# A change to a kernel

A Trainium2 kernel in raw Bass. Each change is traced through the code before it is run; then its result is given, and at the end why.

## The inputs

The reference program's inputs, by name, type and shape:

~~~text
L0_attn_a_x: float32 [2, 2048, 256]
L0_attn_a_Wq: float32 [256, 1024]
L0_attn_a_Wk: float32 [256, 1024]
L0_attn_a_Wv: float32 [256, 1024]
L0_attn_a_Wo: float32 [1024, 256]
L0_attn_a_bo: float32 [256]
L0_attn_b_W_q: float32 [256, 256]
L0_attn_b_W_k: float32 [256, 256]
L0_attn_b_W_v: float32 [256, 256]
L0_attn_b_W_o: float32 [256, 256]
L0_attn_b_log_c: float32 []
L0_attn_b_beta: float32 []
L0_attn_b_attention_bias: float32 []
L0_ffn_W_lin: float32 [256, 256]
L0_ffn_b_lin: float32 [256]
L0_ffn_gate_w: float32 [8, 256]
L0_ffn_left: float32 [8, 256, 4]
L0_ffn_right: float32 [8, 4, 256]
~~~

## The kernel

This version passes the check below. Parts that the changes do not touch are left out, as marked.

~~~python
from contextlib import ExitStack
import concourse.bass as bass
from concourse import mybir
F32 = mybir.dt.float32
F32R = mybir.dt.float32r
BF16 = mybir.dt.bfloat16
U32 = mybir.dt.uint32
ALU = mybir.AluOpType
ACT = mybir.ActivationFunctionType
AX = mybir.AxisListType
P = 128
BATCH, SEQ, D = 2, 2048, 256
TB = SEQ // P
NT = BATCH * TB
KC = D // P
LN_EPS = 1e-5
BANK = 512
# ... lines 18 to 52 left out
def stage_ln_stats(nc, env, name):
    with ExitStack() as ctx:
        stats = ctx.enter_context(nc.sbuf_tensor(f"{name}_stats", [P, NT, 6], F32))
        tmp = ctx.enter_context(nc.sbuf_tensor(f"{name}_tmp", [P, 4, NT], F32))
        stats_done = env.ctx.enter_context(nc.semaphore(f"{name}_stats_done"))
        step = env.ctx.enter_context(nc.semaphore(f"{name}_step"))
        var_done = env.ctx.enter_context(nc.semaphore(f"{name}_var_done"))
        std_done = env.ctx.enter_context(nc.semaphore(f"{name}_std_done"))
# ... lines 61 to 82 left out
        def _(act):
            act.wait_ge(var_done, 1)
            nc.scalar.activation(tmp[:, 1, :], tmp[:, 0, :], ACT.Sqrt, bias=env.ln_eps[:, 0:1],
                                 scale=1.0 / D).then_inc(std_done, 1)
E, R = 8, 4
NB_OUT = D + E + E * R
def stage_ffn(nc, env, name, w_cat, right_aug, out=None):
# ... lines 90 to 92 left out
    with ExitStack() as ctx:
        def sb(n, shape, dt=F32):
            return ctx.enter_context(nc.sbuf_tensor(f"{name}_{n}", shape, dt))
        def sem(n):
            return env.ctx.enter_context(nc.semaphore(f"{name}_{n}"))
# ... lines 98 to 100 left out
        xn = sb("xn", [P, 4, D])
        xnT = sb("xnT", [P, 4, D])
        raw = sb("raw", [P, NT, E + ER])
        prob, rest, hit, first, second = (sb(n, [P, NT, E]) for n in ("prob", "rest", "hit", "first", "second"))
# ... lines 105 to 110 left out
        step, shifted, exp_done, tl_done = sem("step"), sem("shifted"), sem("exp_done"), sem("tl_done")
# ... lines 112 to 152 left out
        def _(dve):
# ... lines 154 to 158 left out
            def base(t, j, first_quad, last_quad):
# ... lines 160 to 162 left out
                nc.vector.tensor_tensor(tiles_of_X(t), ps_joint(j, 0, D), tiles_of_X(t), ALU.add).then_inc(base_added, 1)
# ... lines 164 to 169 left out
            def then(ins):
                done[0] += 1
                ins.then_inc(step, 1)
                dve.wait_ge(step, done[0])
# ... lines 174 to 180 left out
            nc.vector.tensor_tensor(prob[:, :, :], logits, of_row(0), ALU.subtract).then_inc(shifted, 1)
# ... lines 182 to 202 left out
            def add(q0, first_pair):
                for j in range(2):
                    for h in range(2):
# ... lines 206 to 208 left out
                        nc.vector.tensor_tensor(xt, ps_lora(j, h), xt, ALU.add).then_inc(x_added, 1)
# ... lines 210 to 212 left out
        def _(act):
            nc.scalar.preload_act_table_set("exp_and_others")
            def transposed(t, j, first_quad=False):
# ... lines 216 to 218 left out
                nc.scalar.activation(xnT[:, j, :], ps_xT(j), ACT.Copy).then_inc(xT_copied, 1)
# ... lines 220 to 229 left out
            nc.scalar.activation(prob[:, :, :], prob[:, :, :], ACT.Exp).then_inc(exp_done, 1)
# ... lines 231 to 284 left out
IB = 256
NIB = SEQ // IB
SCALE = DH ** -0.5
NEG = -1e30
def stage_attn_a(nc, env, wqk, wv, wo, bo, slopes):
# ... lines 290 to 310 left out
    with ExitStack() as ctx:
        def sb(n, shape, dt=F32):
            return ctx.enter_context(nc.sbuf_tensor(f"a_{n}", shape, dt))
        def sem(n):
            return env.ctx.enter_context(nc.semaphore(f"a_{n}"))
        xnT = sb("xnT", [P, KC, SEQ])
        wqk_sb = sb("wqk", [P, 2, 2, KC, 2, DH])
        wv_sb = sb("wv", [P, KC, 2 * DH])
        wo_sb = sb("wo", [P, D])
# ... lines 320 to 322 left out
        bias = sb("bias", [P, 2, SEQ])
# ... lines 324 to 329 left out
        xn = srow[:, 0, 0:4 * D].rearrange("p (j d) -> p j d", d=D)
# ... lines 331 to 337 left out
        oT = sb("oT", [P, 2, IB])
# ... lines 339 to 343 left out
        scores_done, max_done, nmax_done = sem("scores_done"), sem("max_done"), sem("nmax_done")
        exp_done, zinv_done, zrep_done = sem("exp_done"), sem("zinv_done"), sem("zrep_done")
        probT_done, act_evac, dve_evac = sem("probT_done"), sem("act_evac"), sem("dve_evac")
        zT_done, zT_copied, av_done, oT_done = sem("zT_done"), sem("zT_copied"), sem("av_done"), sem("oT_done")
        op_done, x_added = sem("op_done"), sem("x_added")
        passed = sem("passed")
# ... lines 350 to 355 left out
        def evacuate(eng, copy, u, g, dve_side):
            h, it = u % 2, u // 2
            il = it % 2
            for i, (a, z) in enumerate(evacs[u]):
# ... lines 360 to 362 left out
                eng.wait_ge(probT_done, g * NEV + e + 1)
                if it % 2 == 0 and i == 0 or (it % 2 == 0 and count(on_dve, e) == count(on_dve, evac0[u]) and dve_side):
                    if it >= 2:
                        eng.wait_ge(av_done, g * NIB + it // 2)
                    else:
                        eng.wait_ge(av_done, g * NIB)
# ... lines 369 to 371 left out
        def _(sp):
            sp.dma_start(bo_sb[:, :], bo.to_broadcast([P, D])).then_inc(consts, 16)
            sp.dma_start(slope_sb[:, :], slopes.to_broadcast([P, HA])).then_inc(consts, 16)
            with sp.Fori(0, BATCH) as b:
                with sp.Fori(0, PAIRS) as hp:
                    g = b * PAIRS + hp
                    sp.wait_ge(proj_done, g * NPROJ)
# ... lines 379 to 383 left out
                    sp.dma_start(wv_sb[:, :, :], wv[bass.ds(hp, 1)].rearrange("a p c d -> p (a c) d")).then_inc(w_loaded, 16)
                    sp.wait_ge(op_done, g * NIB)
                    sp.dma_start(wo_sb[:, :], wo[bass.ds(hp, 1)].rearrange("a p d -> p (a d)")).then_inc(wo_loaded, 16)
# ... lines 387 to 395 left out
        def _(dve):
            dve.wait_ge(consts, 32)
            dve.wait_ge(iota_done, 1)
            with dve.Fori(0, BATCH) as b:
                with dve.Fori(0, TB // 4) as quad:
                    for j in range(4):
# ... lines 402 to 404 left out
                        nc.vector.tensor_scalar(xn[:, j, :], xt, env.mean[:, bass.ds(t, 1)],
                                                env.rstd[:, bass.ds(t, 1)], ALU.subtract, ALU.mult).then_inc(xn_done, 1)
                    for j in range(4):
# ... lines 408 to 410 left out
                        nc.vector.tensor_tensor(xt, xt, bo_sb[:, :], ALU.add).then_inc(x_added, 1)
                with dve.Fori(0, PAIRS) as hp:
# ... lines 413 to 418 left out
                    for v in range(NQK):
# ... lines 420 to 423 left out
                        if t == 0:
                            nc.vector.tensor_tensor(q_st[DH:P, h, cols], ps[DH:P, :], q_st[DH:P, h, cols].bitcast(F32),
                                                    ALU.subtract).then_inc(lo_done, 1)
                        else:
                            nc.vector.tensor_tensor(k_lo[:, h, cols], ps, k_hi[:, h, cols].bitcast(F32),
                                                    ALU.subtract).then_inc(lo_done, 1)
                    dve.wait_ge(bias_done, (g + 1) * 2)
                    for s in range(STEPS):
                        u = s
                        if u < UNITS:
# ... lines 434 to 438 left out
                            for i, (a, z) in enumerate(chunks[u]):
                                dve.wait_ge(scores_done, g * NCH + chunk0[u] + i + 1)
                                dve.sem_inc(passed, 1)
                                nc.vector.tensor_tensor_reduce(
                                    out=srow[:, row, a:z], in0=ps_scores(chunk0[u] + i, z - a), in1=bias[:, h, a:z],
                                    scale=1.0, scalar=-3e38, op0=ALU.add, op1=ALU.max,
# ... lines 445 to 462 left out
                        for ib in range(NIB):
                            if av_step[ib] + 1 == s:
                                dve.wait_ge(av_done, g * NIB + ib + 1)
# ... lines 466 to 472 left out
                            if op_step[ib] + 1 == s:
# ... lines 474 to 476 left out
                                nc.vector.tensor_tensor(xt, bank(6), xt, ALU.add).then_inc(x_added, 1)
# ... lines 478 to 481 left out
        def _(act):
            nc.scalar.preload_act_table_set("exp_and_others")
            with act.Fori(0, BATCH) as b:
# ... lines 485 to 490 left out
                with act.Fori(0, PAIRS) as hp:
                    g = b * PAIRS + hp
                    act.wait_ge(av_done, g * NIB)
# ... lines 494 to 497 left out
                    act.wait_ge(scores_done, g * NCH)
# ... lines 499 to 504 left out
                    for s in range(STEPS):
                        if 0 <= s - 1 < UNITS:
# ... lines 507 to 509 left out
                            nc.scalar.activation(srow[:, u % ROWS, 0:n], srow[:, u % ROWS, 0:n], ACT.Exp,
                                                 bias=nmax[:, u:u + 1], scale=SCALE,
                                                 accum_out=zsum[:, u:u + 1]).then_inc(exp_done, 1)
                        for ib in range(NIB):
                            if av_step[ib] == s:
                                act.wait_ge(av_done, g * NIB + ib + 1)
                                act.wait_ge(oT_done, g * NIB + ib)
                                nc.scalar.activation(zT[:, :], bank(6, IB, BANK), ACT.Copy).then_inc(zT_copied, 1)
# ... lines 518 to 520 left out
        def _(pe):
            pe.wait_ge(mask_done, 2)
            with pe.Fori(0, BATCH) as b:
                with pe.Fori(0, TB // 4) as quad:
                    pe.wait_ge(xT_copied, (b * (TB // 4) + quad) * KC)
# ... lines 526 to 531 left out
                pe.wait_ge(xT_copied, (b + 1) * (TB // 4) * KC)
                pe.sem_inc(passed, 1)
                with pe.Fori(0, PAIRS) as hp:
# ... lines 535 to 557 left out
                    def scores(u):
                        it, h = u // 2, u % 2
                        rows = slice(it * P, (it + 1) * P)
                        for i, (a, z) in enumerate(chunks[u]):
# ... lines 562 to 574 left out
                            last.then_inc(scores_done, 1)
# ... lines 576 to 592 left out
                    def product_with_v(ib):
# ... lines 594 to 609 left out
                        last.then_inc(av_done, 1)
# ... lines 611 to 626 left out
                                out_projection(ib)
                        if 0 <= s - LAG < UNITS:
                            transposes(s - LAG)
HB, DB = 16, 16
GUARD = 1e-5
# ... lines 632 to 664 stand in the diff
        v_aug = sb("v_aug", [P, 2, TB, 32])
        cap = sb("cap", [P, 2, TB])
        aug = sb("aug", [P, 2, TB, AUG])
        stack = sb("stack", [P, 2, TB, SPLITS, AUG], BF16)
        arr = sb("arr", [P, 4, TB * HB])
        o_sb = sb("o_sb", [P, BANK])
# ... lines 671 to 684 stand in the diff
        block = ctx.enter_context(nc.Block())
        def bank(i, a=0, b=BANK):
            return env.psum[:, i * BANK + a:i * BANK + b]
        def half_ps(j):
            return env.psum[:, j * 2 * BANK:(j + 1) * 2 * BANK]
# ... lines 690 to 743 stand in the diff
            def of(i):
                return arr[:, i, :].rearrange("p (t h) -> p t h", h=HB)[:, :, bass.ds(h, 1)]
# ... lines 746 to 751 stand in the diff
            step(engine.tensor_copy(cap[:, j, :].unsqueeze(2), of(CAP_K)))
# ... lines 753 to 784 stand in the diff
            with sp.Fori(0, BATCH) as b:
                sp.wait_ge(S["x_added"], b * TB)
                sp.dma_start(w_in, w_qkv.rearrange("(c p) n -> p c n", p=P)).then_inc(S["w_loaded"], 16)
                xs = x_scratch.rearrange("(t p) d -> p t d", p=P)
                for q in range(4):
                    ts = slice(q * NT // 4, (q + 1) * NT // 4)
                    sp.dma_start(xs[:, ts, :], env.X[:, ts, :]).then_inc(S["x_saved"], 16)
                sp.wait_ge(S["raT_copied"], b + 1)
# ... lines 793 to 798 stand in the diff
                        sp.wait_ge(S["scores_read"], (g - 1) * 2 * NCHK)
                    else:
                        sp.wait_ge(S["scores_read"], b * HB * 2 * NCHK)
                    src = ra_scratch[bass.ds(b, 1)].rearrange("a (t h) k -> (a h) t k", h=HB)[bass.ds(h, 1)]
# ... lines 803 to 812 stand in the diff
                for q in range(4):
                    ts = slice(q * NT // 4, (q + 1) * NT // 4)
                    sp.dma_start(env.X[:, ts, :], xs[:, ts, :]).then_inc(S["x_back"], 16)
                sp.wait_ge(S["x_back"], (b + 1) * 64)
                sp.sem_inc(S["passed"], 1)
        @block.gpsimd
        def _(pool):
            count = [0]
            nc.gpsimd.memset(v_aug[:, :, :, :], 0.0).then_inc(S["zeroed"], 1)
            pool.wait_ge(S["zeroed"], 1)
# ... lines 823 to 838 stand in the diff
            def link(ins):
                n_chain[0] += 1
                ins.then_inc(S["chain"], 1)
                dve.wait_ge(S["chain"], n_chain[0])
# ... lines 843 to 845 left out
            link(nc.vector.memset(col(MINUS1), -1.0))
# ... lines 847 to 850 left out
            link(nc.vector.tensor_scalar(col(T, 2), col(T + 2, 2), 1.0, -1.0, ALU.add, ALU.add))
# ... lines 852 to 884 left out
            with dve.Fori(0, BATCH) as b:
                base[0], base[1] = b * FACTORS + n0, 0
                dve.wait_ge(S["x_added"], b * TB)
                def normalize(t):
                    if t >= 4:
                        dve.wait_ge(S["xT_done"], b * TB + t - 3)
                    nc.vector.tensor_scalar(xn[:, t % 4, :], env.X[:, bass.ds(b * TB + t, 1), :].rearrange("p a d -> p (a d)"),
                                            env.mean[:, bass.ds(b * TB + t, 1)], env.rstd[:, bass.ds(b * TB + t, 1)],
                                            ALU.subtract, ALU.mult).then_inc(S["xn_done"], 1)
# ... lines 894 to 907 left out
                nc.vector.tensor_scalar(tmp[:, 2, :], tmp[:, 2, :], col(SC), 1e-30, ALU.mult, ALU.max).then_inc(S["x_all"], 1)
# ... lines 909 to 914 left out
                chained(nc.vector.tensor_scalar(x2, n2, col(NEG_C), 1.0, ALU.mult, ALU.add))
                chained(nc.vector.tensor_scalar(x2, x2, FLOOR, None, ALU.max))
                nc.vector.tensor_scalar(arr[:, CAP_K, :], x2[:, 1, :], 1.0 / GUARD, None, ALU.mult)
                chained(nc.vector.reciprocal(tmp[:, 7, :], x2[:, 1, :]))
                nc.vector.reciprocal(ons[:, 2, :], x2[:, 0, :]).then_inc(S["ra_done"], 1)
                chained(nc.vector.tensor_scalar(arr[:, E_K, :], tmp[:, 7, :], col(C2), None, ALU.mult))
                nc.vector.tensor_tensor(arr[:, EN_K, :], n2[:, 1, :], arr[:, E_K, :], ALU.mult)
                chained(nc.vector.tensor_tensor(f2[:, 1, :], f2[:, 1, :], arr[:, E_K, :], ALU.mult))
                chained(nc.vector.tensor_scalar(f2[:, 1, :], f2[:, 1, :], -2.0, None, ALU.mult))
                chained(nc.vector.reciprocal(tmp[:, 2, :], tmp[:, 2, :]))
                chained(nc.vector.tensor_scalar(tmp[:, 2, :], tmp[:, 2, :], col(XMAX), 1.0, ALU.mult, ALU.min))
                for i, f in enumerate((3, 4, 2)):
# ... lines 927 to 946 stand in the diff
                    dve.wait_ge(S["grpT_done"], g * 4 + i + 1)
                    dst = (qT, kT)[i // 2][:, j, (i % 2) * 1024:(i % 2 + 1) * 1024]
                    nc.vector.tensor_copy(dst, bank(6 + (i + 1) % 2).bitcast(BF16)[0:KST, :]).then_inc(S["grp_copied"], 1)
                def out_copy(g):
                    dve.wait_ge(S["av_done"], av((g + 1) * NCHK))
                    dve.wait_ge(S["oT_done"], g)
                    nc.vector.tensor_copy(o_sb[:, :], out_bank(g_par)).then_inc(S["o_copied"], 1)
                def out_scale(g, h):
# ... lines 955 to 957 left out
                    nc.vector.reciprocal(z.unsqueeze(3), o[:, :, :, DB:DB + 1]).then_inc(S["arr_freed"], 1)
                    dve.wait_ge(S["arr_freed"], g + 1)
                    for i in range(4):
                        dst = t3(tok[:, 0, 4 * i:4 * i + 4, :])[:, :, bass.ds(h, 1), :].rearrange("p t a d -> p t (a d)")
                        last = nc.vector.tensor_tensor(dst, o[:, i, :, 0:DB],
                                                       z[:, i, :].unsqueeze(2).to_broadcast([P, 4, DB]), ALU.mult)
                        last.then_inc(S["o_done"], 1)
                def out_bank(par):
                    return bank(4 + par)
                for i in range(4):
                    group_copied(b * HB, i, 0)
                dve.wait_ge(S["grp_copied"], b * HB * 4 + 4)
                def head(h, j, first, last):
                    nonlocal g_par
                    g = b * HB + h
                    dve.wait_ge(S[f"ra_loaded{j}"], (g - j) * 8 + 16)
# ... lines 974 to 993 stand in the diff
                    head(i * 2 + 2, 0, False, False)
                head(HB - 1, 1, False, True)
                g = b * HB + HB
                g_par = 1
                out_copy(g - 1)
                out_scale(g - 1, HB - 1)
                dve.wait_ge(S["o_done"], g * 4)
                o_all = tok[:, 0, :, :].rearrange("p t n -> p (t n)")
                dve.wait_ge(S["av_done"], av(g * NCHK))
                nc.vector.tensor_tensor(osq, o_all, o_all, ALU.mult).then_inc(S["osq_done"], 1)
                dve.wait_ge(S["osq_done"], b + 1)
                nc.vector.reduce_sum(ons[:, 0, :], osq.rearrange("p (n d) -> p n d", d=DB), AX.X).then_inc(S["osum_done"], 1)
# ... lines 1006 to 1012 left out
                for t in range(TB):
                    dve.wait_ge(S["out_done"], b * TB + t + 1)
                    dve.wait_ge(S["x_back"], (b + 1) * 64)
                    xt = env.X[:, bass.ds(b * TB + t, 1), :].rearrange("p a d -> p (a d)")
                    nc.vector.tensor_tensor(xt, bank(2 + t % 2, 0, D), xt, ALU.add).then_inc(S["x_added"], 1)
# ... lines 1018 to 1022 left out
        def _(act):
            act.wait_ge(S["gz_done"], 1)
            T = 11
            nc.scalar.activation(col(T + 2, 2), col(T, 2), ACT.Exp).then_inc(S["scal"], 1)
            act.wait_ge(S["scal"], 1)
            nc.scalar.activation(col(T + 4, 2), col(T + 2, 2), ACT.Ln, bias=col(ONE)).then_inc(S["scal"], 1)
            act.wait_ge(S["gz_done"], 2)
            nc.scalar.activation(col(SC), col(C), ACT.Sqrt).then_inc(S["scal"], 1)
            act.wait_ge(S["gz_done"], 3)
            nc.scalar.activation(col(T + 9), col(T + 7), ACT.Ln).then_inc(S["scal"], 1)
            with act.Fori(0, BATCH) as b:
                act.wait_ge(S["x_added"], b * TB)
                for q in range(TB // 4 + 1):
# ... lines 1036 to 1040 left out
                    for t in range(max(4 * q - 4, 0), 4 * q):
                        act.wait_ge(S["proj_done"], b * TB + t + 1)
                        ps = half_ps(t % 2)[:, 0:3 * D]
                        if t >= 2:
                            act.wait_ge(S["nsq_done"], b * TB + t - 1)
                        nc.scalar.activation(sq[:, t % 2, :], ps, ACT.Square).then_inc(S["sq_done"], 1)
                        nc.scalar.activation(tok[:, :, t, :], ps.rearrange("p (a n) -> p a n", a=3), ACT.Copy
                                             ).then_inc(S["tok_copied"], 1)
                act.wait_ge(S["nsq_done"], (b + 1) * TB)
                nc.scalar.activation(tmp[:, 0:3, :], nsq, ACT.Sqrt).then_inc(S["root_all"], 1)
                act.wait_ge(S["x_all"], b + 1)
                nc.scalar.activation(tmp[:, 3:5, :], tmp[:, 0:2, :], ACT.Tanh).then_inc(S["th_all"], 1)
# ... lines 1053 to 1090 stand in the diff
                for t in range(TB):
                    act.wait_ge(S["loT_done"], b * TB + t + 1)
                    if t >= 2:
                        act.wait_ge(S["out_done"], b * TB + t - 1)
# ... lines 1095 to 1101 stand in the diff
                    for t in range(4 * q, 4 * q + 4 if q < TB // 4 else 0):
                        pe.wait_ge(S["xn_done"], b * TB + t + 1)
                        for c in range(KC):
                            last = nc.tensor.transpose(bank(4 + c, t % 4 * P, (t % 4 + 1) * P),
                                                       xn[:, t % 4, c * P:(c + 1) * P], env.ident[:, :])
# ... lines 1107 to 1124 left out
                def group(g, i, j):
                    if i == 0:
                        pe.wait_ge(S["stack_done"], g + 1)
                    pe.wait_ge(S["grp_copied"], g * 4 + max(i - 1, 0))
                    ps = bank(6 + (i + 1) % 2).bitcast(BF16)
                    for t in range(8):
                        src = stack[:, i // 2, (i % 2) * 8 + t, :, :].rearrange("p s d -> p (s d)")
                        last = nc.tensor.transpose(ps[0:KST, t * P:(t + 1) * P], src, env.ident_bf[:, :])
                    last.then_inc(S["grpT_done"], 1)
                def scores(g, k, j, first):
                    for s in range(2):
                        n = g * 2 * NCHK + 2 * k + s
                        if first and k == 0:
                            pe.wait_ge(S["scores_read"], g * 2 * NCHK)
                        elif k > 0:
                            pe.wait_ge(S["scores_read"], n - 1)
                        else:
                            pe.wait_ge(S["scores_read"], g * 2 * NCHK - (1 - s))
                        for i in range(2):
                            cs = slice(s * HALF + i * BANK, s * HALF + (i + 1) * BANK)
# ... lines 1145 to 1203 stand in the diff
                    if t >= 2:
                        pe.wait_ge(S["loT_copied"], b * TB + t - 1)
                    for c in range(KC):
                        last = nc.tensor.transpose(bank(t % 2, c * P, (c + 1) * P), tok[:, 0, t, c * P:(c + 1) * P],
                                                   env.ident[:, :])
                    last.then_inc(S["loT_done"], 1)
                transpose_out(0)
                for t in range(TB):
# ... lines 1212 to 1216 left out
                    for c in range(KC):
                        last = nc.tensor.matmul(bank(2 + t % 2, 0, D), oT[:, t % 2, c * P:(c + 1) * P], wo_sb[:, c, :],
                                                start=(c == 0), stop=(c == KC - 1))
                    last.then_inc(S["out_done"], 1)
                pe.wait_ge(S["x_added"], (b + 1) * TB)
# ... lines 1222 to 1227 stand in the diff
        stage_ln_stats(nc, env, "ln0")
        stage_attn_a(nc, env, wqk, wv, wo, bo, slopes)
# ... lines 1230 to 1236 stand in the diff
    import numpy as np
    import concourse.bacc as _bacc
    from concourse.bass_utils import run_bass_kernel_spmd as _run
    i = {k[3:]: np.asarray(v) for k, v in inputs.items()}
    wqk = np.stack([i[n].reshape(KC, P, HA, DH).transpose(2, 1, 0, 3) for n in ("attn_a_Wq", "attn_a_Wk")], 2)
    base = np.float32((2.0 ** 8) ** (1.0 / HA))
    slopes = (np.float32(1.0) / base ** np.arange(1, HA + 1, dtype=np.float32)).reshape(1, HA)
    arrays = {
        "x": i["attn_a_x"].reshape(BATCH * SEQ, D),
        "wqk": wqk,
        "wv": i["attn_a_Wv"].reshape(KC, P, PAIRS, 2 * DH).transpose(2, 1, 0, 3),
        "wo": i["attn_a_Wo"].reshape(PAIRS, 2 * DH, D),
# ... lines 1249 to 1266 left out
~~~

## The check

Each version is built for the chip and then run in the instruction-level simulator with its race detector on. The run must end, and the outputs must be finite and agree with the reference within bounds. A version can fail by a data race, a semaphore race, a deadlock, NaN or inf, wrong values, a read of memory that it has not written, or a refusal by the build. The simulator fills memory that was never written with NaN and refuses most reads of bytes that still belong to an earlier tile.

## Change 1, to the kernel above

~~~diff
--- before.py
+++ after.py
@@ -632,33 +632,40 @@
 FLOOR = 1e-12
 AUG = DB + 2
 SPLITS = 7
-Q_PARTS, K_PARTS = "hmlhmhl", "hmlmhlh"
+Q_PARTS = {"h": (0, 7, 3), "m": (1, 5, 3), "l": (2, 6, 3)}
+K_PARTS = {"h": (3, 6, 1), "m": (0, 2, 1), "l": (2, 7, 4)}
 KST = SPLITS * AUG
 COLS = SEQ
 NCHK = TB
 HALF = COLS // 2
-A_RING, Y_RING = 4, 8
 BATCHED = 4
-SQUARES = "PDPDPDPDPDPDPDPD"
+SQUARES = "DDPD" * 4
+A_SLOTS = [6, 7, 8, 9, 14, 2] * 2 + [6, 7, 8, 9, 14] * 4
+Y_SLOTS = [10, 11, 12, 13, 15, 16, 17, 18, 3, 4, 5] * 2 + [10, 11, 12, 13, 15, 16, 17, 18, 3, 4]
+AHEAD = 16
+V_LAG = 10
+def reuse(slots):
+    n = len(slots)
+    return [next(d for d in range(1, n + 1) if slots[(i - d) % n] == slots[i]) for i in range(n)]
+A_BACK, Y_BACK = reuse(A_SLOTS), reuse(Y_SLOTS)
 MAX_SHIFT = 80.0
 MAX_DIST = 14.4
-def stage_attn_b(nc, env, w_qkv, w_o, scalars, ra_scratch, x_scratch):
+def stage_attn_b(nc, env, w_qkv, w_o, scalars, ra_scratch, x_scratch, kv_scratch):
     with ExitStack() as ctx:
         def sb(n, shape, dt=F32):
             return ctx.enter_context(nc.sbuf_tensor(f"b_{n}", shape, dt))
         def sem(n):
             return env.ctx.enter_context(nc.semaphore(f"b_{n}"))
-        tok = sb("tok", [P, 3, TB, D])
-        y_ring = sb("y_ring", [P, Y_RING // 2, COLS])
+        tiles = sb("tiles", [P, 15, COLS])
         x_ring = env.X[:, :, :].rearrange("p t d -> p (t d)").rearrange("p (s n) -> p s n", n=COLS)
-        a_ring = sb("a_ring", [P, A_RING, COLS])
-        xnT = y_ring[:, 0:KC, :]
-        xn = y_ring[:, 2, :].rearrange("p (j d) -> p j d", d=D)[:, 0:4, :]
-        w_in = y_ring[:, 3, 0:KC * 3 * D].rearrange("p (c n) -> p c n", c=KC)
-        sq = a_ring[:, 0, 0:2 * 3 * D].rearrange("p (j n) -> p j n", j=2)
-        osq = y_ring[:, 0:2, :].rearrange("p a n -> p (a n)")
-        oT = y_ring[:, 2, 0:2 * D].rearrange("p (j n) -> p j n", j=2)
-        wo_sb = y_ring[:, 3, 0:KC * D].rearrange("p (c n) -> p c n", c=KC)
+        tok = tiles[:, 0:6, :].rearrange("p s n -> p (s n)").rearrange("p (a t d) -> p a t d", a=3, d=D)
+        xnT = tiles[:, 10:10 + KC, :]
+        xn = tiles[:, 12, :].rearrange("p (j d) -> p j d", d=D)[:, 0:4, :]
+        w_in = tiles[:, 13, 0:KC * 3 * D].rearrange("p (c n) -> p c n", c=KC)
+        sq = tiles[:, 6, 0:2 * 3 * D].rearrange("p (j n) -> p j n", j=2)
+        osq = tiles[:, 10:12, :].rearrange("p a n -> p (a n)")
+        oT = tiles[:, 12, 0:2 * D].rearrange("p (j n) -> p j n", j=2)
+        wo_sb = tiles[:, 13, 0:KC * D].rearrange("p (c n) -> p c n", c=KC)
         ra_rep = sb("ra_rep", [P, 2, SEQ])
         qT = sb("qT", [KST, 2, SEQ], BF16)
         kT = sb("kT", [KST, 2, SEQ], BF16)
@@ -671,14 +678,15 @@
         zinv = sb("zinv", [P, TB])
         sc = sb("sc", [P, 24])
         NS_Q, E_K, EN_K, CAP_K = range(4)
-        tmp = a_ring[:, 0, :].rearrange("p (i n) -> p i n", n=TB * HB)
-        nsq = a_ring[:, 1, 0:3 * TB * HB].rearrange("p (i n) -> p i n", n=TB * HB)
-        ons = a_ring[:, 2, 0:3 * TB * HB].rearrange("p (i n) -> p i n", n=TB * HB)
-        raT = a_ring[:, 3, 0:2 * P].rearrange("p (c k) -> p c k", c=2)
+        tmp = tiles[:, 6, :].rearrange("p (i n) -> p i n", n=TB * HB)
+        nsq = tiles[:, 7, 0:3 * TB * HB].rearrange("p (i n) -> p i n", n=TB * HB)
+        ons = tiles[:, 8, 0:3 * TB * HB].rearrange("p (i n) -> p i n", n=TB * HB)
+        raT = tiles[:, 9, 0:2 * P].rearrange("p (c k) -> p c k", c=2)
         names = ("scal_loaded scal chain w_loaded wo_loaded zeroed xn_done xT_done xT_copied proj_done tok_copied "
                  "sq_done nsq_done root_all x_all th_all ra_done raT_done raT_copied ra_stored ra_loaded0 ra_loaded1 "
                  "pool_step stack_done grpT_done grp_copied "
-                 "x_saved x_back v_ready scores_done scores_read a_ready sq_D sq_P root_done sum0 sum1 sum2 sum3 ln_done w_done av_done "
+                 "x_saved x_back tok_done kv_saved k_loaded v_loaded0 v_loaded1 v_ready scores_done scores_read a_ready sq_D sq_P "
+                 "root_done sum0 sum1 sum2 sum3 ln_done w_done av_done "
                  "o_copied oT_done o_done osq_done osum_done oroot_done o_scaled loT_done loT_copied out_done "
                  "x_added gz_done arr_freed passed").split()
         S = {n: sem(n) for n in names}
@@ -690,54 +698,41 @@
         (LOGC, BETA, C, SC, NEG_S, SHIFT, XMAX, ONE, MINUS1, C2, NEG_C) = range(11)
         def col(i, n=1):
             return sc[:, i:i + n]
-        def slot(ring, k):
-            return k % ring
-        def y_slot(k):
-            s = k % Y_RING
-            return y_ring[:, s, :] if s < Y_RING // 2 else x_ring[:, s - Y_RING // 2, :]
+        def a_slot(k, j):
+            return tiles[:, A_SLOTS[j * NCHK + k], :]
+        def y_slot(k, j):
+            s = Y_SLOTS[j * NCHK + k]
+            return tiles[:, s, :] if s < 15 else x_ring[:, s - 15, :]
         def av(n):
-            return n + Y_RING
+            return n + AHEAD
+        def y_free(g, k, j):
+            return av(g * NCHK + k + 1 - Y_BACK[j * NCHK + k])
         def summed(g, k):
-            return S[f"sum{k % A_RING}"], (g * (NCHK // A_RING) + k // A_RING + 1) * 16
-        def slot_free(g, k):
-            return S[f"sum{k % A_RING}"], (g * (NCHK // A_RING) + k // A_RING) * 16
+            return S[f"sum{k % 4}"], (g * (NCHK // 4) + k // 4 + 1) * 16
         def squared(g, k):
             return g * SQUARES.count(SQUARES[k]) + SQUARES[:k].count(SQUARES[k])
-        def square_by(eng, engine, name, g, k):
+        def square_by(eng, engine, name, g, k, j):
             if SQUARES[k] != name:
                 return
             eng.wait_ge(S["a_ready"], g * NCHK + k + 1)
-            eng.wait_ge(S["av_done"], g * NCHK + k + 1)
-            a = a_ring[:, slot(A_RING, k), :]
-            engine.tensor_tensor(y_slot(k), a, a, ALU.mult).then_inc(S["sq_" + name], 1)
-        PREP = 20
-        def square_of(k):
-            return ("square", k)
-        def add_of(k):
-            return ("add", k)
-        EVENTS_AT = {2: [square_of(0), square_of(2)],
-                     5: [add_of(0)], 6: [add_of(1)], 7: [add_of(2), add_of(3)],
-                     9: [square_of(4), square_of(6)],
-                     12: [add_of(4), add_of(5)], 14: [add_of(6), add_of(7)]}
-        EVENTS_LATE = [square_of(8), square_of(10), add_of(8), add_of(9), add_of(10), add_of(11),
-                       square_of(12), square_of(14), add_of(12), add_of(13), add_of(14), add_of(15)]
-        def chunk_work(eng, engine, g, events):
-            for what, k in events:
-                if what == "square":
-                    square_by(eng, engine, "P", g, k)
-                else:
-                    eng.wait_ge(S["root_done"], g * NCHK + k + 1)
-                    eng.sem_inc(S["passed"], 1)
-                    engine.dma_start(y_slot(k), a_ring[:, slot(A_RING, k), :], accum_op=ALU.add
-                                     ).then_inc(S[f"sum{k % A_RING}"], 16)
-        def prep(eng, engine, b, h, j, squares=False):
+            eng.wait_ge(S["av_done"], y_free(g, k, j))
+            a = a_slot(k, j)
+            engine.tensor_tensor(y_slot(k, j), a, a, ALU.mult).then_inc(S["sq_" + name], 1)
+        PREP = 16
+        def squares(eng, engine, g, n, j):
+            for k in range(n * BATCHED, (n + 1) * BATCHED):
+                square_by(eng, engine, "P", g, k, j)
+        def sums(eng, engine, g, n, j):
+            for k in range(n * BATCHED, (n + 1) * BATCHED):
+                eng.wait_ge(S["root_done"], g * NCHK + k + 1)
+                eng.sem_inc(S["passed"], 1)
+                engine.dma_start(y_slot(k, j), a_slot(k, j), accum_op=ALU.add).then_inc(S[f"sum{k % 4}"], 16)
+        def prep(eng, engine, b, h, j, alone):
             g = b * HB + h
             n = [0]
             def step(ins):
                 n[0] += 1
                 ins.then_inc(S["pool_step"], 1)
-                if squares:
-                    chunk_work(eng, engine, g - 1, EVENTS_AT.get(n[0], ()))
             def sync():
                 eng.wait_ge(S["pool_step"], g * PREP + n[0])
                 eng.sem_inc(S["passed"], 1)
@@ -746,6 +741,8 @@
             def toks(i):
                 return tok[:, i, :, :].rearrange("p t (h d) -> p t h d", d=DB)[:, :, bass.ds(h, 1), :].rearrange(
                     "p t a d -> p t (a d)")
+            if not alone:
+                squares(eng, engine, g - 1, 0, 1 - j)
             if not (isinstance(h, int) and h < 2):
                 eng.wait_ge(S["scores_read"], (g - 1) * 2 * NCHK)
                 eng.sem_inc(S["passed"], 1)
@@ -753,32 +750,36 @@
             step(engine.tensor_copy(aug[:, 0, :, 0:DB], toks(0)))
             step(engine.tensor_copy(aug[:, 0, :, DB:DB + 1], of(NS_Q)))
             step(engine.memset(aug[:, 0, :, DB + 1:AUG], 1.0))
-            step(engine.tensor_copy(aug[:, 1, :, 0:DB], toks(1)))
             step(engine.tensor_copy(aug[:, 1, :, DB:DB + 1], of(E_K)))
             step(engine.tensor_copy(aug[:, 1, :, DB + 1:AUG], of(EN_K)))
+            if alone:
+                engine.tensor_copy(aug[:, 1, :, 0:DB], toks(1)).then_inc(S["k_loaded"], 16)
+            eng.wait_ge(S["k_loaded"], (g + 1) * 16)
             sync()
             eng.wait_ge(S["grpT_done"], g * 4)
             eng.sem_inc(S["passed"], 1)
-            a2 = aug[:, :, :, :].rearrange("p a t d -> p (a t) d")
-            s2 = stack[:, :, :, :, :].rearrange("p a t s d -> p (a t) s d")
-            for i in range(3):
-                step(engine.tensor_copy(s2[:, :, i, :], a2))
+            for part in "hml":
+                for i, places in enumerate((Q_PARTS, K_PARTS)):
+                    a, z, d = places[part]
+                    dst = stack[:, i, :, a:z:d, :]
+                    step(engine.tensor_copy(dst, aug[:, i, :, :].unsqueeze(2).to_broadcast(list(dst.shape))))
+                if part == "l":
+                    break
                 sync()
-                if i < 2:
-                    step(engine.tensor_tensor(a2, a2, s2[:, :, i, :], ALU.subtract))
-                    sync()
-            for i, order in enumerate((Q_PARTS, K_PARTS)):
-                for n_s in range(3, SPLITS):
-                    step(engine.tensor_copy(stack[:, i, :, n_s, :], stack[:, i, :, "hml".index(order[n_s]), :]))
+                for i, places in enumerate((Q_PARTS, K_PARTS)):
+                    step(engine.tensor_tensor(aug[:, i, :, :], aug[:, i, :, :], stack[:, i, :, places[part][0], :],
+                                              ALU.subtract))
+                sync()
             sync()
             assert n[0] == PREP, n[0]
             eng.sem_inc(S["stack_done"], 1)
-            if squares:
-                chunk_work(eng, engine, g - 1, EVENTS_LATE)
-            if not (isinstance(h, int) and h < 2):
-                eng.wait_ge(S["av_done"], av((g - 1) * NCHK))
-                eng.sem_inc(S["passed"], 1)
-            engine.tensor_copy(v_aug[:, j, :, 0:DB], toks(2)).then_inc(S["v_ready"], 1)
+            if alone:
+                engine.tensor_copy(v_aug[:, j, :, 0:DB], toks(2)).then_inc(S["v_ready"], 1)
+                return
+            for i in range(NCHK // BATCHED):
+                if i:
+                    squares(eng, engine, g - 1, i, 1 - j)
+                sums(eng, engine, g - 1, i, 1 - j)
         @block.sync
         def _(sp):
             sp.dma_start(sc[:, LOGC:BETA + 1], scalars.to_broadcast([P, 2])).then_inc(S["scal_loaded"], 16)
@@ -793,6 +794,22 @@
                 sp.dma_start(ra_scratch[bass.ds(b, 1)].rearrange("a (c p) k -> p (a c) k", p=P), raT
                              ).then_inc(S["ra_stored"], 16)
                 sp.wait_ge(S["ra_stored"], (b + 1) * 16)
+                kv = kv_scratch[bass.ds(b, 1)].rearrange("b a p (t d) -> p (b a) t d", d=D)
+                sp.wait_ge(S["tok_done"], b + 1)
+                for i in range(2):
+                    sp.dma_start(kv[:, i, :, :], tok[:, 1 + i, :, :]).then_inc(S["kv_saved"], 16)
+                sp.wait_ge(S["kv_saved"], (b + 1) * 32)
+                def of_head(i, h):
+                    return kv[:, i, :, :].rearrange("p t (h d) -> p t h d", d=DB)[:, :, bass.ds(h, 1), :].rearrange(
+                        "p t a d -> p t (a d)")
+                def load_k(h):
+                    g = b * HB + h
+                    sp.wait_ge(S["pool_step"], g * PREP)
+                    sp.dma_start(aug[:, 1, :, 0:DB], of_head(0, h)).then_inc(S["k_loaded"], 16)
+                def load_v(h, j):
+                    g = b * HB + h
+                    sp.wait_ge(S["av_done"], av((g - 1) * NCHK))
+                    sp.dma_start(v_aug[:, j, :, 0:DB], of_head(1, h)).then_inc(S[f"v_loaded{j}"], 16)
                 def load_ra(h, j):
                     g = b * HB + h
                     if not (isinstance(h, int) and h < 2):
@@ -803,10 +820,16 @@
                     sp.dma_start(ra_rep[:, j, :].rearrange("p (t k) -> p t k", k=P), src.to_broadcast([P, TB, P])
                                  ).then_inc(S[f"ra_loaded{j}"], 16)
                 load_ra(0, 0)
+                load_k(1)
                 load_ra(1, 1)
+                sp.dma_start(v_aug[:, 1, :, 0:DB], of_head(1, 1)).then_inc(S["v_loaded1"], 16)
                 with sp.Fori(0, HB // 2 - 1) as i:
+                    load_k(i * 2 + 2)
                     load_ra(i * 2 + 2, 0)
+                    load_v(i * 2 + 2, 0)
+                    load_k(i * 2 + 3)
                     load_ra(i * 2 + 3, 1)
+                    load_v(i * 2 + 3, 1)
                 sp.wait_ge(S["av_done"], av((b + 1) * HB * NCHK))
                 sp.dma_start(wo_sb, w_o.rearrange("(c p) n -> p c n", p=P)).then_inc(S["wo_loaded"], 16)
                 sp.wait_ge(S["x_saved"], (b + 1) * 64)
@@ -823,16 +846,17 @@
             nc.gpsimd.memset(v_aug[:, :, :, DB:DB + 1], 1.0).then_inc(S["zeroed"], 1)
             pool.wait_ge(S["zeroed"], 2)
             with pool.Fori(0, BATCH) as b:
-                pool.wait_ge(S["v_ready"], b * HB + 1)
+                pool.wait_ge(S["v_ready"], b + 1)
                 pool.wait_ge(S["x_saved"], (b + 1) * 64)
+                pool.wait_ge(S["kv_saved"], (b + 1) * 32)
                 pool.sem_inc(S["passed"], 1)
-                prep(pool, nc.gpsimd, b, 1, 1, squares=True)
+                prep(pool, nc.gpsimd, b, 1, 1, False)
                 with pool.Fori(0, HB // 2 - 1) as i:
-                    prep(pool, nc.gpsimd, b, i * 2 + 2, 0, squares=True)
-                    prep(pool, nc.gpsimd, b, i * 2 + 3, 1, squares=True)
-                for j in range(0, NCHK, BATCHED):
-                    chunk_work(pool, nc.gpsimd, b * HB + HB - 1,
-                               [square_of(j), square_of(j + 2)] + [add_of(k) for k in range(j, j + BATCHED)])
+                    prep(pool, nc.gpsimd, b, i * 2 + 2, 0, False)
+                    prep(pool, nc.gpsimd, b, i * 2 + 3, 1, False)
+                for n in range(NCHK // BATCHED):
+                    squares(pool, nc.gpsimd, b * HB + HB - 1, n, 1)
+                    sums(pool, nc.gpsimd, b * HB + HB - 1, n, 1)
         @block.vector
         def _(dve):
             n_chain = [0]
@@ -927,20 +951,22 @@
                     dst = tok[:, i, :, :].rearrange("p t n -> p (t n)").rearrange("p (n d) -> p n d", d=DB)
                     chained(nc.vector.tensor_tensor(dst, dst, tmp[:, f, :].unsqueeze(2).to_broadcast([P, TB * HB, DB]),
                                                     ALU.mult))
+                dve.sem_inc(S["tok_done"], 1)
                 dve.wait_ge(S["zeroed"], 2)
                 dve.wait_ge(S["av_done"], av(b * HB * NCHK))
-                prep(dve, nc.vector, b, 0, 0)
+                prep(dve, nc.vector, b, 0, 0, True)
                 def argument(g, k, j, first):
-                    a = a_ring[:, slot(A_RING, k), :]
-                    if k >= A_RING or not first:
-                        dve.wait_ge(*slot_free(g, k))
+                    a = a_slot(k, j)
+                    back = A_BACK[j * NCHK + k]
+                    if k >= back or not first:
+                        dve.wait_ge(*summed(g, k - back))
                     for s in range(2):
                         dve.wait_ge(S["scores_done"], g * 2 * NCHK + 2 * k + s + 1)
                         nc.vector.scalar_tensor_tensor(out=a[:, s * HALF:(s + 1) * HALF],
                                                        in0=ra_rep[:, j, s * HALF:(s + 1) * HALF], scalar=cap[:, j, k:k + 1],
                                                        in1=half_ps(s), op0=ALU.min, op1=ALU.mult).then_inc(S["scores_read"], 1)
-                def clamp(g, k):
-                    a = a_ring[:, slot(A_RING, k), :]
+                def clamp(g, k, j):
+                    a = a_slot(k, j)
                     dve.wait_ge(S["scores_read"], g * 2 * NCHK + 2 * k + 2)
                     nc.vector.tensor_scalar(a, a, 1.0, 1.0 + GUARD, ALU.add, ALU.max).then_inc(S["a_ready"], 1)
                 def group_copied(g, i, j):
@@ -974,20 +1000,20 @@
                     dve.wait_ge(S["pool_step"], (g + 1) * PREP)
                     for k in range(NCHK):
                         argument(g, k, j, first)
-                        if k % BATCHED:
-                            square_by(dve, nc.vector, "D", g, k - 1)
-                        clamp(g, k)
-                        if k % BATCHED == BATCHED - 1:
-                            square_by(dve, nc.vector, "D", g, k)
-                        if not first and k == 9:
+                        if k:
+                            square_by(dve, nc.vector, "D", g, k - 1, j)
+                        clamp(g, k, j)
+                        if not last and 8 <= k < 12:
+                            group_copied(g + 1, k - 8, 1 - j)
+                        if not first and k == 12:
                             g_par = 1 - j
                             out_copy(g - 1)
-                        if not first and k == 11:
+                        if not first and k == 14:
                             out_scale(g - 1, h - 1)
-                        if not last and 11 <= k < 15:
-                            group_copied(g + 1, k - 11, 1 - j)
+                    square_by(dve, nc.vector, "D", g, NCHK - 1, j)
                 g_par = 0
                 dve.wait_ge(S["x_saved"], (b + 1) * 64)
+                dve.wait_ge(S["kv_saved"], (b + 1) * 32)
                 head(0, 0, True, False)
                 with dve.Fori(0, HB // 2 - 1) as i:
                     head(i * 2 + 1, 1, False, False)
@@ -1053,38 +1079,45 @@
                 act.wait_ge(S["raT_done"], b + 1)
                 nc.scalar.activation(raT, bank(6, 0, 2 * P).rearrange("p (c k) -> p c k", c=2), ACT.Copy
                                      ).then_inc(S["raT_copied"], 1)
-                def root(g, k):
+                def root(g, k, j):
                     act.wait_ge(S["sq_" + SQUARES[k]], squared(g, k) + 1)
-                    nc.scalar.activation(y_slot(k), y_slot(k), ACT.Sqrt, bias=col(MINUS1)).then_inc(S["root_done"], 1)
-                def log(g, k):
+                    y = y_slot(k, j)
+                    nc.scalar.activation(y, y, ACT.Sqrt, bias=-1.0).then_inc(S["root_done"], 1)
+                def log(g, k, j):
                     act.wait_ge(*summed(g, k))
-                    nc.scalar.activation(y_slot(k), y_slot(k), ACT.Ln).then_inc(S["ln_done"], 1)
-                def weight(g, k):
+                    y = y_slot(k, j)
+                    nc.scalar.activation(y, y, ACT.Ln).then_inc(S["ln_done"], 1)
+                def weight(g, k, j):
                     act.wait_ge(S["ln_done"], g * NCHK + k + 1)
-                    nc.scalar.activation(y_slot(k), y_slot(k), ACT.Exp, bias=col(SHIFT), scale=col(NEG_S)
-                                         ).then_inc(S["w_done"], 1)
-                def roots(g, n):
+                    y = y_slot(k, j)
+                    nc.scalar.activation(y, y, ACT.Exp, bias=col(SHIFT), scale=col(NEG_S)).then_inc(S["w_done"], 1)
+                def roots(g, n, j):
                     for k in range(n * BATCHED, (n + 1) * BATCHED):
-                        root(g, k)
-                def weights(g, n):
+                        root(g, k, j)
+                def weights(g, n, j):
                     nc.scalar.preload_act_table_set("natural_log_exp_and_others")
                     ks = range(n * BATCHED, (n + 1) * BATCHED)
                     for k in ks:
-                        log(g, k)
+                        log(g, k, j)
                         if k > ks[0]:
-                            weight(g, k - 1)
-                    weight(g, ks[-1])
+                            weight(g, k - 1, j)
+                    weight(g, ks[-1], j)
+                def act_head(g, j, last):
+                    for n in range(NB):
+                        if n + 1 < NB:
+                            roots(g, n + 1, j)
+                        elif not last:
+                            roots(g + 1, 0, 1 - j)
+                        weights(g, n, j)
                 NB = NCHK // BATCHED
                 act.wait_ge(S["x_saved"], (b + 1) * 64)
-                roots(b * HB, 0)
-                with act.Fori(0, HB - 1) as h:
-                    for n in range(NB):
-                        roots(b * HB + h + (n + 1) // NB, (n + 1) % NB)
-                        weights(b * HB + h, n)
-                for n in range(NB):
-                    if n + 1 < NB:
-                        roots(b * HB + HB - 1, n + 1)
-                    weights(b * HB + HB - 1, n)
+                act.wait_ge(S["kv_saved"], (b + 1) * 32)
+                roots(b * HB, 0, 0)
+                act_head(b * HB, 0, False)
+                with act.Fori(0, HB // 2 - 1) as i:
+                    act_head(b * HB + i * 2 + 1, 1, False)
+                    act_head(b * HB + i * 2 + 2, 0, False)
+                act_head(b * HB + HB - 1, 1, True)
                 g = b * HB + HB
                 act.wait_ge(S["osum_done"], b + 1)
                 nc.scalar.activation(ons[:, 1, :], ons[:, 0, :], ACT.Sqrt).then_inc(S["oroot_done"], 1)
@@ -1095,7 +1128,7 @@
                     nc.scalar.activation(oT[:, t % 2, :], bank(t % 2, 0, D), ACT.Copy).then_inc(S["loT_copied"], 1)
         @block.tensor
         def _(pe):
-            pe.sem_inc(S["av_done"], Y_RING)
+            pe.sem_inc(S["av_done"], AHEAD)
             with pe.Fori(0, BATCH) as b:
                 for q in range(TB // 4 + 1):
                     pe.wait_ge(S["xT_copied"], (b * (TB // 4) + q) * KC)
@@ -1145,59 +1178,54 @@
                             last = nc.tensor.matmul(half_ps(s)[:, i * BANK:(i + 1) * BANK], kT[:, j, k * P:(k + 1) * P],
                                                     qT[:, j, cs], start=True, stop=True)
                         last.then_inc(S["scores_done"], 1)
-                def product(g, k, j):
+                def product(g, k, j, v_there=None, before=None):
                     pe.wait_ge(S["w_done"], g * NCHK + k + 1)
                     if k == 0:
-                        pe.wait_ge(S["v_ready"], g + 1)
-                        pe.wait_ge(S["o_copied"], g_before(g))
+                        pe.wait_ge(*v_there)
+                        pe.wait_ge(S["o_copied"], before)
                     for i in range(4):
                         last = nc.tensor.matmul(bank(4 + j)[32 * i:32 * i + 32, :], v_aug[:, j, k, :],
-                                                y_slot(k)[:, i * BANK:(i + 1) * BANK],
+                                                y_slot(k, j)[:, i * BANK:(i + 1) * BANK],
                                                 start=(k == 0), stop=(k == NCHK - 1), skip_group_check=True)
                     last.then_inc(S["av_done"], 1)
-                def products_after(k):
-                    return {BATCHED - 2: [k - 10], BATCHED - 1: [k - 10, k - 9, k - 8]}.get(k % BATCHED, [])
-                def g_before(g):
-                    return g_first[0] if g_first[0] is not None else g - 1
-                g_first = [None]
-                def out_transposes(g):
+                def out_transposes(g, grouped):
                     pe.wait_ge(S["o_copied"], g + 1)
+                    pe.wait_ge(S["grp_copied"], grouped)
                     for c in range(4):
                         last = nc.tensor.transpose(bank(6, c * P, (c + 1) * P), o_sb[:, c * P:(c + 1) * P], env.ident[:, :])
                     last.then_inc(S["oT_done"], 1)
                 for i in range(4):
                     group(b * HB, i, 0)
                 pe.wait_ge(S["grp_copied"], b * HB * 4 + 4)
-                def head(h, j, first, last):
+                def head(h, j, loads, first, last):
                     g = b * HB + h
                     for k in range(NCHK):
                         scores(g, k, j, first)
-                        for m in products_after(k):
-                            if m >= 0:
-                                g_first[0] = b * HB if first else None
-                                product(g, m, j)
-                                g_first[0] = None
-                            elif not first:
-                                product(g - 1, m + NCHK, 1 - j)
-                        if not first and k == 10:
-                            out_transposes(g - 1)
-                        if not last and 11 <= k < 15:
-                            if k == 12:
-                                pe.wait_ge(S["o_done"], g * 4)
+                        m = k - V_LAG
+                        if m >= 0:
+                            v_there = (S["v_ready"], b + 1) if first else (S[f"v_loaded{j}"], loads * 16)
+                            product(g, m, j, v_there, g if first else g - 1)
+                        elif not first:
+                            product(g - 1, m + NCHK, 1 - j)
+                        if not last and 8 <= k < 12:
+                            if k == 9:
+                                pe.wait_ge(S["o_done"], g * 4 - 4 if not first else g * 4)
                                 pe.wait_ge(S["scores_read"], g * 2 * NCHK)
-                            group(g + 1, k - 11, 1 - j)
+                            group(g + 1, k - 8, 1 - j)
+                        if not first and k == 13:
+                            out_transposes(g - 1, (g + 2) * 4 if not last else (g + 1) * 4)
                     if not last:
                         pe.wait_ge(S["grp_copied"], (g + 2) * 4)
                         pe.sem_inc(S["passed"], 1)
-                head(0, 0, True, False)
+                head(0, 0, 0, True, False)
                 with pe.Fori(0, HB // 2 - 1) as i:
-                    head(i * 2 + 1, 1, False, False)
-                    head(i * 2 + 2, 0, False, False)
-                head(HB - 1, 1, False, True)
+                    head(i * 2 + 1, 1, b * (HB // 2) + i + 1, False, False)
+                    head(i * 2 + 2, 0, b * (HB // 2 - 1) + i + 1, False, False)
+                head(HB - 1, 1, b * (HB // 2) + HB // 2, False, True)
                 g = b * HB + HB
-                for k in range(NCHK - Y_RING, NCHK):
+                for k in range(NCHK - V_LAG, NCHK):
                     product(g - 1, k, 1)
-                out_transposes(g - 1)
+                out_transposes(g - 1, g * 4)
                 pe.wait_ge(S["o_scaled"], b + 1)
                 pe.wait_ge(S["wo_loaded"], (b + 1) * 16)
                 def transpose_out(t):
@@ -1222,6 +1250,7 @@
 def program(nc, x, wqk, wv, wo, bo, slopes, w_cat, right_aug, w_qkv, w_o, scalars, out):
     ra_scratch = nc.dram_tensor("ra_scratch", (BATCH, TB * HB, P), F32).ap()
     x_scratch = nc.dram_tensor("x_scratch", (BATCH * SEQ, D), F32).ap()
+    kv_scratch = nc.dram_tensor("kv_scratch", (BATCH, 2, P, TB * D), F32).ap()
     with ExitStack() as ctx:
         env = make_env(nc, ctx)
         stage_load(nc, env, x)
@@ -1230,7 +1259,7 @@
         stage_ln_stats(nc, env, "ln1")
         stage_ffn(nc, env, "ffn0", w_cat, right_aug)
         stage_ln_stats(nc, env, "ln2")
-        stage_attn_b(nc, env, w_qkv, w_o, scalars, ra_scratch, x_scratch)
+        stage_attn_b(nc, env, w_qkv, w_o, scalars, ra_scratch, x_scratch, kv_scratch)
         stage_ln_stats(nc, env, "ln3")
         stage_ffn(nc, env, "ffn1", w_cat, right_aug, out=out)
 def kernel(**inputs):
~~~

### Trace

1. Hunks in order.
- Constants: `Q_PARTS`/`K_PARTS` become slices, `SQUARES = "DDPD" * 4`, `A_SLOTS`, `Y_SLOTS`, `AHEAD = 16`, `V_LAG = 10`, back distances.
- Buffers: one `tiles` [P,15,2048]; tok, xnT, xn, w_in, sq, tmp, nsq, ons, raT, osq, oT, wo_sb become views of it.
- Semaphores added: tok_done, kv_saved, k_loaded, v_loaded0/1. sum0..sum3 stay, indexed `k % 4`.
- `prep`: PREP 16, K tokens by DMA, squares and sums of the previous head on Pool.
- SP: kv store, `load_k`, `load_v`.
- DVE: `argument` waits on `summed(g, k - back)`; group copies move to k=8..11, out_copy to 12, out_scale to 14.
- ACT: `act_head`, immediate bias -1.0.
- PE: products lag by 10, groups at 8..11, out transposes at 13.
- Program: `kv_scratch` in DRAM.

2. Slots. `A_SLOTS` has 12+20=32 entries. j=0 uses 6,7,8,9,14,2 twice, then 6,7,8,9; j=1 starts 14,6,7,8,9,14. `Y_SLOTS` has 22+10=32, and index 16 is slot 16. X gives four slots, 15..18. tok takes tiles 0..5: Q in 0,1, K in 2,3, V in 4,5. Neither list contains 0 or 1, so Q survives. Slots 2..5 are overwritten only after DVE passes `dve.wait_ge(S["kv_saved"], (b + 1) * 32)`; Pool passes the same wait. Space grows 112 to 120 KiB; the full total cannot be formed.

3. Is the split arithmetic preserved? Q has h at 0,3,6, m at 1,4, l at 2,5; K has m at 0,1, l at 2,6, h at 3,4,5. The pairs are hm, mm, ll, hh, mh, lh, hl, the same seven as before. The subtract reads `places[part][0]`, which holds the part just copied, after `sync()`. Steps: 6 before the split, then 2+2+2+2+2=10, so 16 = PREP.

4. Who writes `aug` K columns and `v_aug`? For head 0 DVE copies both from tok. For head 1, SP's `load_k(1)` waits `pool_step >= (b*16+1)*16`, so prep 0 is finished. k_loaded gets one 16 per head and each load follows the preceding prep, which itself waited for the previous 16; values stay ordered. The unguarded `v_aug[:, 1]` load follows `load_k(1)`, hence DVE's `wait_ge(S["zeroed"], 2)`; in batch 1 it also follows x_added. `load_v(2,0)` waits all products of head 0. v_loaded1 gets 8 per batch and v_loaded0 gets 7, matching PE's `b*8+i+1` and `b*7+i+1`.

5. Y reuse. Index 0: slot 10 was last at 22, back 10, so the wait for g=0,k=0 is 16+1-10=7, met by the initial 16. Index 10: slot 5 was last at 21, back 21, wait 6. Index 19 (head 1, k=3): back 11, product 8 of head 0. ACT performs weights batch 2 of head 0 before `roots(g + 1, 0, ...)`, and PE issues product 8 after scores(1,2), so no cycle. For k=15 in head 0, product 4 is needed: weights batch 1 precedes roots batch 3. No cycle there either.

6. A reuse, index arithmetic. Index 5 has back 26, giving `summed(g, -21)`: sum3, (4g-5)*16. Chunk 11 of head g-2 gives sum3, (4(g-2)+3)*16, the same. Negative indices therefore name the right chunk.

7. PSUM banks. Group 1 of the next head writes bank 6 at k=9 after `o_done >= g*4-4`, so out_scale(g-2) has read it. out_transposes at k=13 waits for all next-head group copies. The first product into bank 4+j waits `o_copied >= g-1`. DVE reaches out_copy at k=12 after PE's last old product at k=9. These close.

8. Does each sum semaphore still have one DMA in flight? Before, `slot_free(g, k)` made argument(k+4) wait for the sum of chunk k, so chunk k+4 could not be squared, rooted or added before chunk k landed. Now j=0 has back 6 at k=6 and 7: argument(6) waits sum0 for chunk 0; argument(7) waits sum1 for chunk 1.

9. Follow chunk 5 of a j=0 head, which also increments sum1. Pool issues it after `squares` for k=6 (`a_ready` of 7 chunks) and `root_done >= g*16+6`. root(5) waits for DVE's square of 5, and DVE runs it between argument(6) and clamp(6). clamp(6) supplies a_ready 7. All of this precedes argument(7), the first wait for chunk 1's sum. ACT does `roots(g, 1, j)` before `weights(g, 0, j)`, so log(1)'s wait also comes later. Pool's own line order is sums 0..3, squares for 6, sums 4, 5, with no wait on sum1.

10. Thus chunk 1's DMA and chunk 5's DMA can both be outstanding on sum1 when argument(7) waits for (4g+1)*16. Is the shared Pool queue an order? The Trainium skill's DMA page says DMAs sharing an engine are not ordered in their writes, that 16 engines post +1 independently, and that two DMAs sharing one semaphore can meet the first's wait early. So the queue does not close it. j=1 has the same hole one chunk later: root(6) needs only Pool's square of 6, while sum2 for chunk 2 is first awaited in argument(7).

11. Might the product or Y waits close it? Square 5's y_free names product k-10 or k-11 of older work; for g=0 it is met by the initial 16. It says nothing about chunk 1's sum. The hole exists already in head 0.

12. Remaining operand: `bias=-1.0` on Sqrt. ScalarE accepts immediate bias by the Trainium skill's ScalarE page; whether the builder wants a stored constant is not shown, so nothing rests on it. `memset(col(MINUS1))` is left unused and harmless.

13. Weighing: slots, split pairs, loads, banks and progress hold up. The flaw is four sum semaphores kept while the A ring became five or six deep, so a wait on sum1 or sum2 can be met by increments of two unordered DMAs. Data loss through an early pass would be a consequence; the semaphore itself is met first. In practice chunk 1 usually lands early, so values may look right, and if completions on Pool's queue were taken as ordered the version would pass. The forecast is a semaphore race.

Verdict before the run: it fails with a semaphore race (chance of passing: 38 in 100).

### Result

The version failed with a semaphore race.

~~~text
SemaphoreRace: Pool (I-4228) increments semaphore 202:b_sum1 from 16 to 32 and is not ordered after DVE (I-5380)'s wait for it >= 16, which can be met by Pool (I-4203) (incremented it to 16) and also by this update: on hardware the wait may pass after either.
~~~

## Why change 1 failed

Another version passed the same check. Against the failing version:

~~~diff
--- before.py
+++ after.py
@@ -686,7 +686,7 @@
                  "sq_done nsq_done root_all x_all th_all ra_done raT_done raT_copied ra_stored ra_loaded0 ra_loaded1 "
                  "pool_step stack_done grpT_done grp_copied "
                  "x_saved x_back tok_done kv_saved k_loaded v_loaded0 v_loaded1 v_ready scores_done scores_read a_ready sq_D sq_P "
-                 "root_done sum0 sum1 sum2 sum3 ln_done w_done av_done "
+                 "root_done sum0 sum1 sum2 sum3 sum4 sum5 sum6 sum7 ln_done w_done av_done "
                  "o_copied oT_done o_done osq_done osum_done oroot_done o_scaled loT_done loT_copied out_done "
                  "x_added gz_done arr_freed passed").split()
         S = {n: sem(n) for n in names}
@@ -708,7 +708,7 @@
         def y_free(g, k, j):
             return av(g * NCHK + k + 1 - Y_BACK[j * NCHK + k])
         def summed(g, k):
-            return S[f"sum{k % 4}"], (g * (NCHK // 4) + k // 4 + 1) * 16
+            return S[f"sum{k % 8}"], (g * (NCHK // 8) + k // 8 + 1) * 16
         def squared(g, k):
             return g * SQUARES.count(SQUARES[k]) + SQUARES[:k].count(SQUARES[k])
         def square_by(eng, engine, name, g, k, j):
@@ -726,7 +726,7 @@
             for k in range(n * BATCHED, (n + 1) * BATCHED):
                 eng.wait_ge(S["root_done"], g * NCHK + k + 1)
                 eng.sem_inc(S["passed"], 1)
-                engine.dma_start(y_slot(k, j), a_slot(k, j), accum_op=ALU.add).then_inc(S[f"sum{k % 4}"], 16)
+                engine.dma_start(y_slot(k, j), a_slot(k, j), accum_op=ALU.add).then_inc(S[f"sum{k % 8}"], 16)
         def prep(eng, engine, b, h, j, alone):
             g = b * HB + h
             n = [0]
@@ -958,7 +958,7 @@
                 def argument(g, k, j, first):
                     a = a_slot(k, j)
                     back = A_BACK[j * NCHK + k]
-                    if k >= back or not first:
+                    if back < 8 and (k >= back or not first):
                         dve.wait_ge(*summed(g, k - back))
                     for s in range(2):
                         dve.wait_ge(S["scores_done"], g * 2 * NCHK + 2 * k + s + 1)
~~~

The message names `b_sum1`, a DVE wait for 16 and a Pool increment from 16 to 32. By the printed arithmetic that wait is `dve.wait_ge(*summed(g, k - back))` in head 0 at k=7: back 6, chunk 1, value 16. The two Pool updates are likely the add DMAs of chunks 1 and 5, both on `S[f"sum{k % 4}"]`.

Chunk 5 needs `root_done` 6 and, by Pool's line order, `a_ready` 7. Both are reachable once clamp(6) is done, before argument(7) waits. Nothing orders chunk 5's increments after that wait or after chunk 1's increments, which the wait counts.

In the passing kernel `slot_free(g, k)` with `A_RING` 4 made argument(5) wait for chunk 1's sum first.

The repair's `k % 8` in `summed` and in the DMA, with names up to `sum7`, makes chunk 9 the next user. Its root follows log(1) on ACT, and it needs argument(9), which follows argument(7). `back < 8` drops only the back-26 wait, already covered by `out_copy`'s `av_done` wait in the head before. This is a cure.

The rule is in the message and in the DMA skill page: two DMAs in flight on one semaphore can jointly reach the count. That page reports stale data on trn2, so a chip could overwrite slot 7 while chunk 1's add still reads it (not run).

The trace in hindsight. The forecast was right, by the cause the message gives. Steps 8 to 10 decided it: back 6 at k=7, chunk 5's DMA reachable before that wait, and no order across the engines that serve Pool's queue. Recounted: slots, backs 5, 6, 10, 11, 21 and 26, waits 7 and 6, 16 prep steps, seven split pairs, 8 and 7 V loads. Step 13 lists "sum1 or sum2"; j=0 also exposes sum3, since chunk 7's add can be issued before argument(9) waits for chunk 3 and while chunk 3's add is still in flight. The result settles step 13's doubt about Pool's queue order and shows that the build accepted step 12's immediate bias. Step 4's order for zeroing stands in printed lines, and the other version's pass agrees with it.

To carry over. When a buffer ring is deepened while its DMA completion semaphores keep their old count, check for each wait whether the next DMA on that semaphore can be issued both before the wait is passed and before the DMAs that the wait counts have landed; the old ring depth may have been what kept one in flight.
